# A change to a kernel

A Trainium2 kernel in Tile for eight cores. Each change is traced through the code before it is run; then its result is given, and at the end why.

## The inputs

From the reference program:

~~~python
kernel_name = 'mk_sandwich_d1_jaxref_r2_5a92f1'
~~~

The reference program's inputs, by name, type and shape, before any split over the cores:

~~~text
L0_attn_x: bfloat16 [2, 4096, 512]
L0_attn_W_qkvz: bfloat16 [512, 4096]
L0_attn_W_ba: bfloat16 [512, 16]
L0_attn_conv_w: bfloat16 [3072, 1, 4]
L0_attn_dt_bias: bfloat16 [8]
L0_attn_A_log: bfloat16 [8]
L0_attn_norm_weight: bfloat16 [128]
L0_attn_W_out: bfloat16 [1024, 512]
L0_ffn_weight: bfloat16 [512, 512]
L0_ffn_ln_gamma: bfloat16 [512]
L0_ffn_ln_beta: bfloat16 [512]
~~~

## The kernel

This version passes the check below.

~~~python
import concourse.bass as bass
import concourse.tile as tile
from concourse import mybir
BF = mybir.dt.bfloat16
F32 = mybir.dt.float32
ALU = mybir.AluOpType
ACTF = mybir.ActivationFunctionType
AX = mybir.AxisListType
PSUM = bass.MemoryType.PSUM
MESH = ("core_a", "core_b", "hbm")
GROUPS = [[0, 1, 2, 3, 4, 5, 6, 7]]
P = 128
NR = 8
LEVELS = (2, 4, 8, 16, 32, 64)
def input_shard_spec():
    return {
        "L0_attn_W_qkvz": (None, MESH),
        "L0_attn_W_ba": (None, MESH),
        "L0_attn_dt_bias": (MESH,),
        "L0_attn_A_log": (MESH,),
    }
def kernel(tc, ins, outs):
    nc = tc.nc
    ins = {k: v[tuple(slice(None) for _ in v.shape)] for k, v in ins.items()}
    x = ins["L0_attn_x"].flatten_outer_dims()
    out = outs[0]
    import contextlib
    with contextlib.ExitStack() as es:
        ep = lambda **k: es.enter_context(tc.tile_pool(**k))
        const = ep(name="const", bufs=1)
        big = ep(name="big", bufs=3)
        ln = ep(name="ln", bufs=2)
        un = ep(name="un", bufs=2)
        sc = ep(name="sc", bufs=2)
        po = ep(name="po", bufs=1)
        psA = ep(name="psA", bufs=3, space=PSUM)
        psP = ep(name="psP", bufs=1, space=PSUM)
        psI = ep(name="psI", bufs=2, space=PSUM)
        psS = ep(name="psS", bufs=2, space=PSUM)
        ident = const.tile([P, P], BF, name="ident")
        tri = const.tile([P, P], BF, name="tri")
        low = const.tile([P, P], BF, name="low")
        m1 = const.tile([P, P], BF, name="m1")
        ones = const.tile([P, P], BF, name="ones")
        onesf = const.tile([P, P], F32, name="onesf")
        nhalf = const.tile([P, 16], F32, name="nhalf")
        phalf = const.tile([P, 16], F32, name="phalf")
        nc.vector.memset(ones[:], 1.0)
        nc.vector.memset(onesf[:], 1.0)
        nc.vector.memset(nhalf[:], -0.5)
        nc.vector.memset(phalf[:], 0.5)
        nc.gpsimd.affine_select(ident[:], ones[:], pattern=[[1, P]], compare_op=ALU.is_equal, fill=0.0, base=0, channel_multiplier=-1)
        nc.gpsimd.affine_select(tri[:], ones[:], pattern=[[1, P]], compare_op=ALU.is_ge, fill=0.0, base=0, channel_multiplier=-1)
        nc.gpsimd.affine_select(low[:], ones[:], pattern=[[-1, P]], compare_op=ALU.is_gt, fill=0.0, base=0, channel_multiplier=1)
        nc.vector.memset(m1[:], -1.0)
        maskb = const.tile([P, P], BF, name="maskb")
        nc.gpsimd.memset(maskb[:], 0.0)
        nc.gpsimd.affine_select(maskb[:], maskb[:], pattern=[[1, P]], compare_op=ALU.is_ge, fill=-1e30, base=0, channel_multiplier=-1)
        m1v = m1[:].rearrange("p (n two) -> p n two", two=2)
        nc.gpsimd.affine_select(m1v, m1v, pattern=[[2, 64], [1, 2]], compare_op=ALU.is_equal, fill=0.0, base=-1, channel_multiplier=-1)
        nc.vector.memset(m1v[:, :, 0], 0.0)
        mask = {}
        for b in LEVELS:
            mk = const.tile([P, 64], BF, name=f"mask{b}")
            nc.vector.memset(mk[:], -1.0)
            v = mk[:].rearrange("p (n b) -> p n b", b=b)
            nc.gpsimd.affine_select(v, v, pattern=[[-2 * b, 64 // b], [0, b]], compare_op=ALU.is_ge, fill=0.0, base=-b, channel_multiplier=1)
            nc.gpsimd.affine_select(v, v, pattern=[[2 * b, 64 // b], [0, b]], compare_op=ALU.is_ge, fill=0.0, base=2 * b - 1, channel_multiplier=-1)
            mask[b] = mk
        pid = nc.sync.partition_id()
        row0 = pid * P + (pid // 4) * (4096 - 512)
        wq = const.tile([P, 4, 512], BF, name="wq")
        nc.scalar.dma_start(out=wq[:], in_=ins["L0_attn_W_qkvz"].rearrange("(k p) n -> p k n", p=P))
        wba = const.tile([P, 4, 2], BF, name="wba")
        nc.scalar.dma_start(out=wba[:], in_=ins["L0_attn_W_ba"].rearrange("(k p) n -> p k n", p=P))
        every = {}
        def gather(g):
            xo = ln.tile([P, 512], BF, name="xo")
            nc.sync.dma_start(out=xo[:], in_=x[bass.ds(row0 + g * 512, P), :])
            send = ln.tile([P, 4, P], BF, name="send")
            mv = ln.tile([P, 2], F32, name="mv")
            rs = ln.tile([P, 1], F32, name="rs")
            st = ln.tile([P, 6], F32, name="st")
            nc.vector.bn_stats(st[:], xo[:])
            nc.vector.bn_aggr(mv[:], st[:])
            nc.vector.tensor_scalar(rs[:], mv[:, 1:2], 1e-5, None, op0=ALU.add)
            nc.gpsimd.tensor_tensor(rs[:], rs[:], nhalf[:, :1], op=ALU.pow)
            xn = ln.tile([P, 512], BF, name="xn")
            nc.vector.tensor_scalar(xn[:], xo[:], mv[:, 0:1], rs[:, 0:1], op0=ALU.subtract, op1=ALU.mult)
            pt = psP.tile([P, 4, P], BF, name="pt", tag="p")
            for k in range(4):
                nc.tensor.transpose(pt[:, k, :], xn[:, k * P : (k + 1) * P], ident[:])
            nc.scalar.copy(send[:], pt[:])
            ev = big.tile([P, 8, 4, P], BF, name="every")
            sv = send[:].rearrange("p k t -> p (k t)")
            evv = ev[:].rearrange("p r k t -> p r (k t)")
            with tc.collective(replica_groups=GROUPS, shared_outs=[evv], sems=1, stream="ag") as cc:
                (recv,) = cc.sems
                inc = cc.remote_dma_broadcast_einops(evv, sv, remote_sem=recv, repeat="R p f -> S p R f")
                cc.wait_inc(recv, inc, acquire=[evv])
            every[g] = ev
        gather(0)
        gather(1)
        cwb = const.tile([P, 3, 4], BF, name="cwb")
        pid2 = nc.sync.partition_id()
        for s in range(3):
            nc.sync.dma_start(out=cwb[:, s, :], in_=ins["L0_attn_conv_w"][bass.ds(pid2 * P + s * 1024, P), 0, :])
        cwf = const.tile([P, 3, 4], F32, name="cwf")
        nc.vector.tensor_copy(cwf[:], cwb[:])
        diag = const.tile([P, 3, 4, P], BF, name="diag")
        for s in range(3):
            for j in range(4):
                nc.vector.tensor_scalar(diag[:, s, j, :], ident[:], cwf[:, s, j : j + 1], None, op0=ALU.mult)
        dtb = const.tile([P, 2], BF, name="dtb")
        nc.scalar.dma_start(out=dtb[:, 0:1], in_=ins["L0_attn_dt_bias"].unsqueeze(0).to_broadcast([P, 1]))
        nc.scalar.dma_start(out=dtb[:, 1:2], in_=ins["L0_attn_A_log"].unsqueeze(0).to_broadcast([P, 1]))
        dtf = const.tile([P, 2], F32, name="dtf")
        nc.vector.tensor_copy(dtf[:], dtb[:])
        nea = const.tile([P, 1], F32, name="nea")
        nc.scalar.activation(nea[:], dtf[:, 1:2], ACTF.Exp)
        nc.vector.tensor_scalar(nea[:], nea[:], -1.0, None, op0=ALU.mult)
        wo = const.tile([P, 8, 512], BF, name="wo")
        nc.scalar.dma_start(out=wo[:], in_=ins["L0_attn_W_out"].rearrange("(h p) n -> p h n", p=P))
        nwb = const.tile([P, 1], BF, name="nwb")
        nc.scalar.dma_start(out=nwb[:], in_=ins["L0_attn_norm_weight"].unsqueeze(1))
        nwf = const.tile([P, 1], F32, name="nwf")
        nc.vector.tensor_copy(nwf[:], nwb[:])
        wos = wo
        nc.vector.tensor_scalar(wos[:], wo[:], nwf[:], None, op0=ALU.mult)
        wf = po.tile([P, 4, 512], BF, name="wf", tag="eo", bufs=2)
        nc.scalar.dma_start(out=wf[:], in_=ins["L0_ffn_weight"].rearrange("(k p) n -> p k n", p=P))
        lgb = const.tile([P, 2, 512], BF, name="lgb")
        nc.scalar.dma_start(out=lgb[:, 0, :], in_=ins["L0_ffn_ln_gamma"].unsqueeze(0).to_broadcast([P, 512]))
        nc.scalar.dma_start(out=lgb[:, 1, :], in_=ins["L0_ffn_ln_beta"].unsqueeze(0).to_broadcast([P, 512]))
        wsum = const.tile([P, 1], F32, name="wsum")
        nc.vector.tensor_reduce(wsum[:], wf[:].rearrange("p k n -> p (k n)"), axis=AX.X, op=ALU.add, apply_absolute_value=True)
        pb = psA.tile([P, 1], F32, name="pb", tag="a")
        nc.tensor.matmul(pb[:], lhsT=onesf[:], rhs=wsum[:], start=True, stop=True)
        fbeta = const.tile([P, 1], F32, name="fbeta")
        nc.vector.tensor_scalar(fbeta[:], pb[:], 1.0 / (512 * 512), None, op0=ALU.mult)
        thr = const.tile([P, 2], F32, name="thr")
        nc.vector.tensor_scalar(thr[:, 0:1], fbeta[:], 1e-5, 0.5, op0=ALU.add, op1=ALU.mult)
        nc.vector.tensor_scalar(thr[:, 1:2], fbeta[:], 1e-5, -0.5, op0=ALU.add, op1=ALU.mult)
        fb128 = const.tile([P, 1], F32, name="fb128")
        nc.vector.tensor_scalar(fb128[:], fbeta[:], 1.0 / 128.0, None, op0=ALU.mult)
        wneg = const.tile([P, 4, 512], BF, name="wneg")
        wt = wneg
        nc.vector.tensor_scalar(wneg[:], wf[:], thr[:, 1:2], None, op0=ALU.is_lt)
        nc.vector.scalar_tensor_tensor(wt[:], wf[:], thr[:, 0:1], wneg[:], op0=ALU.is_gt, op1=ALU.subtract)
        Yb = [const.tile([P, 8, P], BF, name=f"Y{b}") for b in LEVELS]
        for t in Yb:
            nc.gpsimd.memset(t[:], 0.0)
        Sf = const.tile([P, 2, P], F32, name="Sf")
        nc.vector.memset(Sf[:], 0.0)
        Sb0 = sc.tile([P, 2, P], BF, name="Sb")
        nc.vector.memset(Sb0[:], 0.0)
        state = {"Sb": Sb0, "silu": None}
        def bc(ap, n=8):
            return ap.unsqueeze(2).to_broadcast([P, n, P])
        def b8(t):
            return t[:].unsqueeze(1).to_broadcast([P, 8, P])
        def scalars(g):
            ev = every[g]
            pba = psA.tile([P, 8, 2], F32, name="pba", tag="a")
            for r in range(8):
                for k in range(4):
                    nc.tensor.matmul(pba[:, r, :], lhsT=ev[:, r, k, :], rhs=wba[:, k, :], start=(k == 0), stop=(k == 3))
            xa = un.tile([P, 8], F32, name="xa")
            nc.vector.tensor_scalar(xa[:], pba[:, :, 1], dtf[:, 0:1], None, op0=ALU.add)
            ab = un.tile([P, 2, 8], F32, name="ab")
            nc.vector.scalar_tensor_tensor(ab[:, 0, :], xa[:], -1.0, xa[:], op0=ALU.mult, op1=ALU.max)
            nc.vector.tensor_copy(ab[:, 1, :], pba[:, :, 0])
            with contextlib.ExitStack() as st:
                if state["silu"] is not None:
                    st.enter_context(tc.issue_after(state["silu"].ins))
                pre_ = nc.scalar.preload_act_table_set("natural_log_exp_and_others")
            with tc.issue_after(pre_.ins):
                nc.scalar.activation(ab[:], ab[:], ACTF.Exp, scale=-1.0)
                lnv = un.tile([P, 8], F32, name="lnv")
                nc.scalar.activation(lnv[:], ab[:, 0, :], ACTF.Ln, bias=1.0)
                beta = un.tile([P, 8], F32, name="beta")
                nc.vector.tensor_scalar(beta[:], ab[:, 1, :], 1.0, None, op0=ALU.add)
                nc.vector.reciprocal(beta[:], beta[:])
                nc.vector.scalar_tensor_tensor(xa[:], xa[:], 0.0, lnv[:], op0=ALU.max, op1=ALU.add)
                gb = un.tile([P, 8], BF, name="gb")
                nc.vector.tensor_scalar(gb[:], xa[:], nea[:], None, op0=ALU.mult)
                pg = psA.tile([P, 3, 8], F32, name="pg", tag="a")
                for q, w in enumerate((tri, low, ones)):
                    nc.tensor.matmul(pg[:, q, :], lhsT=w[:], rhs=gb[:], start=True, stop=True)
                ng = un.tile([P, 8], F32, name="ng")
                nc.vector.tensor_scalar(ng[:], pg[:, 0, :], -1.0, None, op0=ALU.mult)
                eg = un.tile([P, 3, 8], F32, name="eg", bufs=4)
                nc.scalar.activation(eg[:], pg[:], ACTF.Exp)
                neG = un.tile([P, 8], F32, name="neG", bufs=4)
                nc.vector.tensor_scalar(neG[:], eg[:, 0, :], -1.0, None, op0=ALU.mult)
                D = un.tile([P, 8, P], BF, name="D")
                last = None
                for hh in range(2):
                    pd = psA.tile([P, 4, P], F32, name="pd", tag="a")
                    nc.tensor.matmul(pd[:], lhsT=ident[:], rhs=maskb[:].unsqueeze(1).to_broadcast([P, 4, P]), start=True, stop=False)
                    for t in range(4):
                        r = hh * 4 + t
                        nc.tensor.matmul(pd[:, t, :], lhsT=gb[:, r : r + 1].to_broadcast([P, P]), rhs=tri[:], start=False, stop=(t == 3))
                    for t in range(4):
                        r = hh * 4 + t
                        last = nc.scalar.activation(D[:, r, :], pd[:, t, :], ACTF.Exp, bias=ng[:, r : r + 1])
            return dict(beta=beta, D=D, eG=eg[:, 0, :], eR=eg[:, 1, :], eL=eg[:, 2, :], neG=neG[:], last=last)
        prevpj = [None, None]
        def proj(g, d, gate):
            ev = every[g]
            kq = un.tile([P, 8, 2, P], BF, name="kq", bufs=3)
            vT = un.tile([P, 8, P], BF, name="vT", bufs=1)
            zs = un.tile([P, 8, P], BF, name="zs", bufs=3)
            pjs = [un.tile([P, 3, 512], BF, name="pj", tag=f"pj{b}") for b in range(2)]
            for s in (1, 0, 2):
                for b in range(2):
                    r0 = b * 4
                    pj = pjs[b]
                    pp = psA.tile([P, 512], F32, name="pp", tag="a")
                    for k in range(4):
                        nc.tensor.matmul(pp[:], lhsT=wq[:, k, s * P : (s + 1) * P], rhs=ev[:, r0 : r0 + 4, k, :], start=(k == 0), stop=(k == 3))
                    nc.scalar.copy(pj[:, s, :], pp[:])
                for b in range(2):
                    r0 = b * 4
                    pj = pjs[b]
                    pc = psA.tile([P, 512], F32, name="pc", tag="a")
                    for j in (3, 2, 1, 0):
                        m = 3 - j
                        prev = prevpj[b]
                        fin = j == 0
                        nc.tensor.matmul(pc[:, m:512], lhsT=diag[:, s, j, :], rhs=pj[:, s, 0 : 512 - m], start=(j == 3), stop=(fin and prev is None))
                        if m and prev is not None:
                            nc.tensor.matmul(pc[:, 0:m], lhsT=diag[:, s, j, :], rhs=prev[:, s, 512 - m : 512], start=False, stop=fin)
                    dst = vT[:, r0 : r0 + 4, :] if s == 2 else kq[:, r0 : r0 + 4, 1 - s, :]
                    with tc.issue_after(gate.ins):
                        nc.scalar.activation(dst, pc[:].rearrange("p (t c) -> p t c", t=4), ACTF.Silu)
            for b in range(2):
                prevpj[b] = pjs[b]
                pz = psA.tile([P, 4, P], F32, name="pz", tag="a")
                for t in range(4):
                    for k in range(4):
                        nc.tensor.matmul(pz[:, t, :], lhsT=ev[:, b * 4 + t, k, :], rhs=wq[:, k, 384:512], start=(k == 0), stop=(k == 3))
                with tc.issue_after(gate.ins):
                    state["silu"] = nc.scalar.activation(zs[:, b * 4 : b * 4 + 4, :], pz[:], ACTF.Silu)
            sq = un.tile([P, 8, 2, P], BF, name="sq", bufs=1)
            nc.vector.tensor_tensor(sq[:], kq[:], kq[:], op=ALU.mult)
            pn = psA.tile([P, 2, 8], F32, name="pn", tag="a")
            for t in range(8):
                for s in range(2):
                    nc.tensor.matmul(pn[:, s, t : t + 1], lhsT=sq[:, t, s, :], rhs=ones[:, 0:1], start=True, stop=True)
            ke = un.tile([P, 8], F32, name="ke")
            qe = un.tile([P, 8], F32, name="qe", bufs=3)
            nc.vector.tensor_scalar(ke[:], pn[:, 0, :], 1e-6, None, op0=ALU.add)
            nc.vector.tensor_scalar(qe[:], pn[:, 1, :], 1e-6, 128e-6, op0=ALU.add, op1=ALU.mult)
            sk = un.tile([P, 8], F32, name="sk")
            nc.gpsimd.tensor_tensor(sk[:], ke[:], phalf[:, :8], op=ALU.pow)
            cc_ = un.tile([P, 8], F32, name="cc", bufs=3)
            nc.vector.reciprocal(cc_[:], ke[:])
            nc.vector.tensor_tensor(cc_[:], cc_[:], d["beta"][:], op=ALU.mult)
            kd = un.tile([P, 8, P], BF, name="kd", bufs=3)
            vs = un.tile([P, 8, P], BF, name="vs", bufs=3)
            ptk = psA.tile([P, 8, P], BF, name="ptk", tag="a")
            for t in range(8):
                nc.tensor.transpose(ptk[:, t, :], kq[:, t, 0, :], ident[:])
            for t in range(8):
                nc.scalar.activation(kd[:, t, :], ptk[:, t, :], ACTF.Copy, scale=d["eR"][:, t : t + 1])
            A = un.tile([P, 8, P], BF, name="A")
            at = un.tile([P, 8, P], BF, name="at", bufs=3)
            for hh in range(2):
                pk = psA.tile([P, 4, P], F32, name="pk", tag="a")
                for t in range(4):
                    r = hh * 4 + t
                    nc.tensor.matmul(pk[:, t, :], lhsT=kq[:, r, 0, :], rhs=kq[:, r, 0, :], start=True, stop=True)
                for t in range(4):
                    r = hh * 4 + t
                    nc.vector.scalar_tensor_tensor(A[:, r, :], pk[:, t, :], cc_[:, r : r + 1], d["D"][:, r, :], op0=ALU.mult, op1=ALU.mult)
                pq = psA.tile([P, 4, P], F32, name="pq", tag="a")
                for t in range(4):
                    r = hh * 4 + t
                    nc.tensor.matmul(pq[:, t, :], lhsT=kq[:, r, 0, :], rhs=kq[:, r, 1, :], start=True, stop=True)
                nc.vector.tensor_tensor(at[:, hh * 4 : hh * 4 + 4, :], pq[:], d["D"][:, hh * 4 : hh * 4 + 4, :], op=ALU.mult)
            U = un.tile([P, 8, P], BF, name="U", bufs=3)
            nc.vector.tensor_tensor(U[:], A[:], b8(m1), op=ALU.mult)
            nc.vector.tensor_tensor(U[:], U[:], b8(ident), op=ALU.add)
            ptv = psA.tile([P, 8, P], BF, name="ptv", tag="a")
            for t in range(8):
                nc.tensor.transpose(ptv[:, t, :], vT[:, t, :], ident[:])
            for t in range(8):
                nc.scalar.activation(vs[:, t, :], ptv[:, t, :], ACTF.Copy, scale=sk[:, t : t + 1])
            return dict(d, kq=kq, zs=zs, qe=qe, c=cc_, at=at, kd=kd, vs=vs, U=U, A=A)
        def invert(d):
            U, A = d["U"], d["A"]
            T = un.tile([P, 8, P], BF, name="T", bufs=1)
            ptt = psI.tile([P, 8, P], BF, name="ptt", tag="i")
            for t in range(8):
                nc.tensor.transpose(ptt[:, t, :], U[:, t, :], ident[:])
            nc.scalar.copy(T[:], ptt[:])
            for li, bs in enumerate(LEVELS):
                n = 64 // bs
                Y = Yb[li]
                half = lambda ap, o: ap.rearrange("p t (n two c) -> p t n two c", two=2, c=bs)[:, :, :, o, :]
                py = psI.tile([P, 8, n, bs], F32, name="py", tag="i")
                for t in range(8):
                    nc.tensor.matmul(py[:, t], lhsT=A[:, t, :], rhs=half(T[:], 0)[:, t], start=True, stop=True)
                if bs >= 32:
                    for i in range(n):
                        rows = slice((2 * i + 1) * bs, (2 * i + 2) * bs)
                        nc.scalar.mul(half(Y[:], 0)[rows, :, i, :], py[rows, :, i, :], -1.0)
                else:
                  nc.vector.tensor_tensor(half(Y[:], 0), py[:], mask[bs][:].rearrange("p (n c) -> p n c", c=bs).unsqueeze(1).to_broadcast([P, 8, n, bs]), op=ALU.mult)
                pu = psI.tile([P, 8, n, bs], F32, name="pu", tag="i")
                for t in range(8):
                    nc.tensor.matmul(pu[:, t], lhsT=Y[:, t, :], rhs=half(U[:], 1)[:, t], start=True, stop=True)
                if bs != 64:
                    pT = psI.tile([P, 8, n, bs], F32, name="pT", tag="i")
                    nc.tensor.matmul(pT[:], lhsT=ident[:], rhs=half(T[:], 0), start=True, stop=False)
                    for t in range(8):
                        nc.tensor.matmul(pT[:, t], lhsT=U[:, t, :], rhs=half(Y[:], 0)[:, t], start=False, stop=(t == 7))
                    nc.scalar.copy(half(T[:], 0), pT[:])
                if bs == 64:
                    nc.scalar.copy(U[0:64, :, 64:128], pu[0:64, :, 0, :])
                else:
                    nc.vector.tensor_tensor(half(U[:], 1), pu[:], half(U[:], 1), op=ALU.add)
        def scan(d):
            hs = po.tile([P, 8, P], BF, name="hs", bufs=2)
            o = un.tile([P, 8, P], BF, name="o", bufs=1)
            ov = o[:].rearrange("p (b t) c -> p b t c", b=2)
            ssq = un.tile([P, 8], F32, name="ssq")
            for t in range(4):
                Sb = state["Sb"]
                pw = psS.tile([P, 2, 2, P], F32, name="pw", tag="s")
                for b in range(2):
                    for s in range(2):
                        nc.tensor.matmul(pw[:, b, s, :], lhsT=d["kq"][:, b * 4 + t, s, :], rhs=Sb[:, b, :], start=True, stop=True)
                w = sc.tile([P, 2, P], BF, name="w")
                qs = sc.tile([P, 2, P], F32, name="qs")
                for b in range(2):
                    r = b * 4 + t
                    nc.vector.scalar_tensor_tensor(w[:, b, :], pw[:, b, 0, :], d["neG"][:, r : r + 1], d["vs"][:, r, :], op0=ALU.mult, op1=ALU.add)
                for b in range(2):
                    r = b * 4 + t
                    nc.scalar.activation(qs[:, b, :], pw[:, b, 1, :], ACTF.Copy, scale=d["eG"][:, r : r + 1])
                pv = psS.tile([P, 2, P], F32, name="pv", tag="s")
                for b in range(2):
                    nc.tensor.matmul(pv[:, b, :], lhsT=d["U"][:, b * 4 + t, :], rhs=w[:, b, :], start=True, stop=True)
                u = sc.tile([P, 2, P], BF, name="u")
                for b in range(2):
                    r = b * 4 + t
                    nc.scalar.activation(u[:, b, :], pv[:, b, :], ACTF.Copy, scale=d["c"][:, r : r + 1])
                pS = psS.tile([P, 2, 2, P], F32, name="pS", tag="s")
                for b in range(2):
                    nc.tensor.matmul(pS[:, b, 0, :], lhsT=d["kd"][:, b * 4 + t, :], rhs=u[:, b, :], start=True, stop=True)
                for b in range(2):
                    nc.tensor.matmul(pS[:, b, 1, :], lhsT=d["at"][:, b * 4 + t, :], rhs=u[:, b, :], start=True, stop=True)
                nb = sc.tile([P, 2, P], BF, name="Sb")
                for b in range(2):
                    r = b * 4 + t
                    nc.vector.scalar_tensor_tensor(nb[:, b, :], Sf[:, b, :], d["eL"][:, r : r + 1], pS[:, b, 0, :], op0=ALU.mult, op1=ALU.add)
                for b in range(2):
                    r = b * 4 + t
                    nc.vector.scalar_tensor_tensor(Sf[:, b, :], Sf[:, b, :], d["eL"][:, r : r + 1], pS[:, b, 0, :], op0=ALU.mult, op1=ALU.add)
                state["Sb"] = nb
                nc.vector.tensor_tensor(ov[:, :, t, :], pS[:, :, 1, :], qs[:], op=ALU.add)
                for b in range(2):
                    r = b * 4 + t
                    jk = sc.tile([P, P], BF, name="jk")
                    nc.scalar.activation(jk[:], o[:, r, :], ACTF.Square, accum_out=ssq[:, r : r + 1])
            s_ = un.tile([P, 8], F32, name="s_")
            nc.vector.scalar_tensor_tensor(s_[:], ssq[:], 1.0 / 128.0, d["qe"][:], op0=ALU.mult, op1=ALU.add)
            nc.gpsimd.tensor_tensor(s_[:], s_[:], nhalf[:, :8], op=ALU.pow)
            h = un.tile([P, 8, P], BF, name="h", bufs=1)
            for r in range(8):
                nc.vector.scalar_tensor_tensor(h[:, r, :], o[:, r, :], s_[:, r : r + 1], d["zs"][:, r, :], op0=ALU.mult, op1=ALU.mult)
            pth = psS.tile([P, 8, P], BF, name="pth", tag="s")
            for r in range(8):
                nc.tensor.transpose(pth[:, r, :], h[:, r, :], ident[:])
            nc.scalar.copy(hs[:], pth[:])
            return hs
        def exchange(hs):
            hr = po.tile([P, 8, P], BF, name="hr", bufs=2)
            with tc.collective(replica_groups=GROUPS, shared_outs=[hr[:]], sems=1, stream="a2a") as cc:
                (recv,) = cc.sems
                inc = cc.remote_dma_broadcast_einops(hr[:], hs[:], remote_sem=recv, rearrange="R p S f -> S p R f")
                cc.wait_inc(recv, inc, acquire=[hr[:]])
            return hr
        def post(g, hr):
            pa = psP.tile([P, 512], F32, name="pa", tag="p")
            for r in range(8):
                nc.tensor.matmul(pa[:], lhsT=hr[:, r, :], rhs=wos[:, r, :], start=(r == 0), stop=(r == 7))
            st = po.tile([P, 6], F32, name="fst")
            mv = po.tile([P, 3, 2], F32, name="fmv")
            rr = po.tile([P, 8], F32, name="frr")
            nc.vector.bn_stats(st[:], pa[:])
            nc.vector.bn_aggr(mv[:, 0, :], st[:])
            nc.vector.tensor_scalar(rr[:, 0:1], mv[:, 0, 1:2], 1e-5, None, op0=ALU.add)
            nc.gpsimd.tensor_tensor(rr[:, 0:1], rr[:, 0:1], nhalf[:, 0:1], op=ALU.pow)
            x1 = po.tile([P, 512], F32, name="x1")
            xr = po.tile([P, 512], BF, name="xr")
            nc.sync.dma_start(out=xr[:], in_=x[bass.ds(row0 + g * 512, P), :])
            nc.vector.scalar_tensor_tensor(x1[:], pa[:], rr[:, 0:1], xr[:], op0=ALU.mult, op1=ALU.add)
            nc.vector.tensor_tensor(rr[:, 6:7], mv[:, 0, 0:1], rr[:, 0:1], op=ALU.mult)
            st2 = po.tile([P, 6], F32, name="fst2")
            nc.vector.bn_stats(st2[:], x1[:])
            nc.vector.bn_aggr(mv[:, 1, :], st2[:])
            nc.vector.tensor_scalar(rr[:, 1:2], mv[:, 1, 1:2], 1.0 + 1e-3, 1e-8, op0=ALU.mult, op1=ALU.add)
            nc.gpsimd.tensor_tensor(rr[:, 1:2], rr[:, 1:2], nhalf[:, 0:1], op=ALU.pow)
            xn = po.tile([P, 512], F32, name="fxn")
            nc.vector.scalar_tensor_tensor(xn[:], x1[:], mv[:, 1, 0:1], lgb[:, 0, :], op0=ALU.subtract, op1=ALU.mult)
            nc.vector.scalar_tensor_tensor(xn[:], xn[:], rr[:, 1:2], lgb[:, 1, :], op0=ALU.mult, op1=ALU.add)
            nc.vector.tensor_reduce(rr[:, 2:3], xn[:], axis=AX.X, op=ALU.max, apply_absolute_value=True)
            nc.vector.reciprocal(rr[:, 3:4], rr[:, 2:3])
            nc.vector.tensor_scalar(rr[:, 3:4], rr[:, 3:4], 128.0, None, op0=ALU.mult)
            nc.vector.tensor_scalar(rr[:, 4:5], rr[:, 2:3], fb128[:], None, op0=ALU.mult)
            xq = po.tile([P, 512], BF, name="xq")
            nc.vector.tensor_scalar(xn[:], xn[:], rr[:, 3:4], 128.0 - 1e-5, op0=ALU.mult, op1=ALU.min)
            nc.vector.tensor_scalar(xq[:], xn[:], -128.0 + 1e-5, None, op0=ALU.max)
            ptx = psP.tile([P, 4, P], BF, name="ptx", tag="p")
            for k in range(4):
                nc.tensor.transpose(ptx[:, k, :], xq[:, k * P : (k + 1) * P], ident[:])
            xt = po.tile([P, 4, P], BF, name="xt")
            nc.scalar.copy(xt[:], ptx[:])
            py = psP.tile([P, 512], F32, name="pyf", tag="p")
            for k in range(4):
                nc.tensor.matmul(py[:], lhsT=xt[:, k, :], rhs=wt[:, k, :], start=(k == 0), stop=(k == 3))
            st3 = po.tile([P, 6], F32, name="fst3")
            nc.vector.bn_stats(st3[:], py[:])
            nc.vector.bn_aggr(mv[:, 2, :], st3[:])
            nc.vector.tensor_tensor(rr[:, 5:6], rr[:, 4:5], rr[:, 4:5], op=ALU.mult)
            nc.vector.tensor_scalar(rr[:, 5:6], rr[:, 5:6], mv[:, 2, 1:2], 1e-5, op0=ALU.mult, op1=ALU.add)
            nc.gpsimd.tensor_tensor(rr[:, 5:6], rr[:, 5:6], nhalf[:, 0:1], op=ALU.pow)
            nc.vector.tensor_tensor(rr[:, 5:6], rr[:, 5:6], rr[:, 4:5], op=ALU.mult)
            yo = po.tile([P, 512], F32, name="yo", tag="fxn")
            nc.vector.scalar_tensor_tensor(rr[:, 7:8], mv[:, 2, 0:1], rr[:, 5:6], rr[:, 6:7], op0=ALU.mult, op1=ALU.add)
            nc.vector.tensor_scalar(rr[:, 7:8], rr[:, 7:8], -1.0, None, op0=ALU.mult)
            nc.scalar.activation(yo[:], py[:], ACTF.Identity, bias=rr[:, 7:8], scale=rr[:, 5:6])
            ob = po.tile([P, 512], BF, name="ob")
            nc.vector.tensor_tensor(ob[:], yo[:], x1[:], op=ALU.add)
            eo = po.tile([P, 8, 512], BF, name="eo", bufs=2)
            with tc.collective(replica_groups=GROUPS, shared_outs=[eo[:]], sems=1, stream="out") as cc:
                (recv,) = cc.sems
                inc = cc.remote_dma_broadcast_einops(eo[:], ob[:], remote_sem=recv, repeat="R p f -> S p R f")
                cc.wait_inc(recv, inc, acquire=[eo[:]])
            for b in range(2):
                nc.sync.dma_start(out=out[b, g * 512 : (g + 1) * 512, :].rearrange("(r p) c -> p r c", p=P), in_=eo[:, b * 4 : b * 4 + 4, :])
        data = {}
        hsend = {}
        pre = {0: scalars(0)}
        for step in range(NR + 3):
            if 2 <= step + 2 < NR:
                gather(step + 2)
            if step >= 3:
                post(step - 3, hsend.pop(step - 3))
            if 2 <= step < NR + 2:
                hs = scan(data.pop(step - 2))
                hsend[step - 2] = exchange(hs)
            if step + 1 < NR:
                d1 = scalars(step + 1)
            if 1 <= step <= NR:
                invert(data[step - 1])
            if step < NR:
                data[step] = proj(step, pre.pop(step), d1["last"])
            if step + 1 < NR:
                pre[step + 1] = d1
~~~

## The check

Each version is built for the chip and then run in the instruction-level simulator with its race detector on. The run must end, and the outputs must be finite and agree with the reference within bounds. A version can fail by a data race, a semaphore race, a deadlock, NaN or inf, wrong values, a read of memory that it has not written, or a refusal by the build. The simulator fills memory that was never written with NaN and refuses most reads of bytes that still belong to an earlier tile. Tile gives a tile its slot at its first write; tiles of one tag take their slots in the order in which the code first writes them, while other ready work may be reordered; a deadlock over slots is found when the kernel is built.

## Change 1, to the kernel above

~~~diff
--- before.py
+++ after.py
@@ -33,10 +33,12 @@
         un = ep(name="un", bufs=2)
         sc = ep(name="sc", bufs=2)
         po = ep(name="po", bufs=1)
-        psA = ep(name="psA", bufs=3, space=PSUM)
+        psA = ep(name="psA", bufs=2, space=PSUM)
+        psC = ep(name="psC", bufs=1, space=PSUM)
         psP = ep(name="psP", bufs=1, space=PSUM)
         psI = ep(name="psI", bufs=2, space=PSUM)
-        psS = ep(name="psS", bufs=2, space=PSUM)
+        psS = ep(name="psS", bufs=1, space=PSUM)
+        psO = ep(name="psO", bufs=1, space=PSUM)
         ident = const.tile([P, P], BF, name="ident")
         tri = const.tile([P, P], BF, name="tri")
         low = const.tile([P, P], BF, name="low")
@@ -155,13 +157,13 @@
         Sb0 = sc.tile([P, 2, P], BF, name="Sb")
         nc.vector.memset(Sb0[:], 0.0)
         state = {"Sb": Sb0, "silu": None}
-        def bc(ap, n=8):
-            return ap.unsqueeze(2).to_broadcast([P, n, P])
+        def after(inst):
+            return contextlib.nullcontext() if inst is None else tc.issue_after(inst.ins)
         def b8(t):
             return t[:].unsqueeze(1).to_broadcast([P, 8, P])
         def scalars(g):
             ev = every[g]
-            pba = psA.tile([P, 8, 2], F32, name="pba", tag="a")
+            pba = psC.tile([P, 8, 2], F32, name="pba", tag="c")
             for r in range(8):
                 for k in range(4):
                     nc.tensor.matmul(pba[:, r, :], lhsT=ev[:, r, k, :], rhs=wba[:, k, :], start=(k == 0), stop=(k == 3))
@@ -184,7 +186,7 @@
                 nc.vector.scalar_tensor_tensor(xa[:], xa[:], 0.0, lnv[:], op0=ALU.max, op1=ALU.add)
                 gb = un.tile([P, 8], BF, name="gb")
                 nc.vector.tensor_scalar(gb[:], xa[:], nea[:], None, op0=ALU.mult)
-                pg = psA.tile([P, 3, 8], F32, name="pg", tag="a")
+                pg = psC.tile([P, 3, 8], F32, name="pg", tag="c")
                 for q, w in enumerate((tri, low, ones)):
                     nc.tensor.matmul(pg[:, q, :], lhsT=w[:], rhs=gb[:], start=True, stop=True)
                 ng = un.tile([P, 8], F32, name="ng")
@@ -194,21 +196,25 @@
                 neG = un.tile([P, 8], F32, name="neG", bufs=4)
                 nc.vector.tensor_scalar(neG[:], eg[:, 0, :], -1.0, None, op0=ALU.mult)
                 D = un.tile([P, 8, P], BF, name="D")
+                EG = un.tile([P, 8, P], BF, name="EG")
                 last = None
                 for hh in range(2):
-                    pd = psA.tile([P, 4, P], F32, name="pd", tag="a")
-                    nc.tensor.matmul(pd[:], lhsT=ident[:], rhs=maskb[:].unsqueeze(1).to_broadcast([P, 4, P]), start=True, stop=False)
+                    pd = psC.tile([P, 4, P], F32, name="pd", tag="c")
                     for t in range(4):
                         r = hh * 4 + t
-                        nc.tensor.matmul(pd[:, t, :], lhsT=gb[:, r : r + 1].to_broadcast([P, P]), rhs=tri[:], start=False, stop=(t == 3))
+                        with after(first if t else None):
+                            mm = nc.tensor.matmul(pd[:, t, :], lhsT=gb[:, r : r + 1].to_broadcast([P, P]), rhs=tri[:], start=(t == 0), stop=True, skip_group_check=True)
+                        first = first if t else mm
+                    nc.scalar.activation(EG[:, hh * 4 : hh * 4 + 4, :], pd[:], ACTF.Exp)
+                    nc.tensor.matmul(pd[:], lhsT=ident[:], rhs=maskb[:].unsqueeze(1).to_broadcast([P, 4, P]), start=False, stop=True, skip_group_check=True)
                     for t in range(4):
                         r = hh * 4 + t
                         last = nc.scalar.activation(D[:, r, :], pd[:, t, :], ACTF.Exp, bias=ng[:, r : r + 1])
-            return dict(beta=beta, D=D, eG=eg[:, 0, :], eR=eg[:, 1, :], eL=eg[:, 2, :], neG=neG[:], last=last)
+            return dict(beta=beta, D=D, EG=EG, eG=eg[:, 0, :], eR=eg[:, 1, :], eL=eg[:, 2, :], neG=neG[:], last=last)
         prevpj = [None, None]
         def proj(g, d, gate):
             ev = every[g]
-            kq = un.tile([P, 8, 2, P], BF, name="kq", bufs=3)
+            kq = un.tile([P, 8, 2, P], BF, name="kq")
             vT = un.tile([P, 8, P], BF, name="vT", bufs=1)
             zs = un.tile([P, 8, P], BF, name="zs", bufs=3)
             pjs = [un.tile([P, 3, 512], BF, name="pj", tag=f"pj{b}") for b in range(2)]
@@ -242,52 +248,60 @@
                         nc.tensor.matmul(pz[:, t, :], lhsT=ev[:, b * 4 + t, k, :], rhs=wq[:, k, 384:512], start=(k == 0), stop=(k == 3))
                 with tc.issue_after(gate.ins):
                     state["silu"] = nc.scalar.activation(zs[:, b * 4 : b * 4 + 4, :], pz[:], ACTF.Silu)
-            sq = un.tile([P, 8, 2, P], BF, name="sq", bufs=1)
-            nc.vector.tensor_tensor(sq[:], kq[:], kq[:], op=ALU.mult)
-            pn = psA.tile([P, 2, 8], F32, name="pn", tag="a")
-            for t in range(8):
-                for s in range(2):
-                    nc.tensor.matmul(pn[:, s, t : t + 1], lhsT=sq[:, t, s, :], rhs=ones[:, 0:1], start=True, stop=True)
-            ke = un.tile([P, 8], F32, name="ke")
-            qe = un.tile([P, 8], F32, name="qe", bufs=3)
-            nc.vector.tensor_scalar(ke[:], pn[:, 0, :], 1e-6, None, op0=ALU.add)
-            nc.vector.tensor_scalar(qe[:], pn[:, 1, :], 1e-6, 128e-6, op0=ALU.add, op1=ALU.mult)
-            sk = un.tile([P, 8], F32, name="sk")
-            nc.gpsimd.tensor_tensor(sk[:], ke[:], phalf[:, :8], op=ALU.pow)
-            cc_ = un.tile([P, 8], F32, name="cc", bufs=3)
-            nc.vector.reciprocal(cc_[:], ke[:])
-            nc.vector.tensor_tensor(cc_[:], cc_[:], d["beta"][:], op=ALU.mult)
+            D = d["D"]
+            sq = un.tile([P, 2, 8, P], BF, name="sq", bufs=1)
+            nn = []
+            for s in range(2):
+                nc.vector.tensor_tensor(sq[:, s], kq[:, :, s, :], kq[:, :, s, :], op=ALU.mult)
+                pn = psA.tile([P, 8], F32, name="pn", tag="a")
+                for t in range(8):
+                    nc.tensor.matmul(pn[:, t : t + 1], lhsT=sq[:, s, t, :], rhs=ones[:, 0:1], start=True, stop=True)
+                e = un.tile([P, 8], F32, name=("ke", "qe")[s], bufs=3)
+                if s == 0:
+                    nc.vector.tensor_scalar(e[:], pn[:], 1e-6, None, op0=ALU.add)
+                    cc_ = un.tile([P, 8], F32, name="cc")
+                    nc.vector.reciprocal(cc_[:], e[:])
+                    nc.vector.tensor_tensor(cc_[:], cc_[:], d["beta"][:], op=ALU.mult)
+                    ec = un.tile([P, 8], F32, name="ec")
+                    nc.vector.tensor_tensor(ec[:], cc_[:], d["eR"], op=ALU.mult)
+                    sk = un.tile([P, 8], F32, name="sk")
+                    nc.gpsimd.tensor_tensor(sk[:], e[:], phalf[:, :8], op=ALU.pow)
+                    for r in range(8):
+                        nc.vector.tensor_scalar(D[:, r, :], D[:, r, :], cc_[:, r : r + 1], None, op0=ALU.mult)
+                else:
+                    nc.vector.tensor_scalar(e[:], pn[:], 1e-6, 128e-6, op0=ALU.add, op1=ALU.mult)
+                    qe = e
+            kt = un.tile([P, 8, P], BF, name="kt")
             kd = un.tile([P, 8, P], BF, name="kd", bufs=3)
             vs = un.tile([P, 8, P], BF, name="vs", bufs=3)
             ptk = psA.tile([P, 8, P], BF, name="ptk", tag="a")
             for t in range(8):
                 nc.tensor.transpose(ptk[:, t, :], kq[:, t, 0, :], ident[:])
-            for t in range(8):
-                nc.scalar.activation(kd[:, t, :], ptk[:, t, :], ACTF.Copy, scale=d["eR"][:, t : t + 1])
+            nc.scalar.copy(kt[:], ptk[:])
             A = un.tile([P, 8, P], BF, name="A")
             at = un.tile([P, 8, P], BF, name="at", bufs=3)
-            for hh in range(2):
-                pk = psA.tile([P, 4, P], F32, name="pk", tag="a")
-                for t in range(4):
-                    r = hh * 4 + t
-                    nc.tensor.matmul(pk[:, t, :], lhsT=kq[:, r, 0, :], rhs=kq[:, r, 0, :], start=True, stop=True)
-                for t in range(4):
-                    r = hh * 4 + t
-                    nc.vector.scalar_tensor_tensor(A[:, r, :], pk[:, t, :], cc_[:, r : r + 1], d["D"][:, r, :], op0=ALU.mult, op1=ALU.mult)
-                pq = psA.tile([P, 4, P], F32, name="pq", tag="a")
-                for t in range(4):
-                    r = hh * 4 + t
-                    nc.tensor.matmul(pq[:, t, :], lhsT=kq[:, r, 0, :], rhs=kq[:, r, 1, :], start=True, stop=True)
-                nc.vector.tensor_tensor(at[:, hh * 4 : hh * 4 + 4, :], pq[:], d["D"][:, hh * 4 : hh * 4 + 4, :], op=ALU.mult)
             U = un.tile([P, 8, P], BF, name="U", bufs=3)
-            nc.vector.tensor_tensor(U[:], A[:], b8(m1), op=ALU.mult)
-            nc.vector.tensor_tensor(U[:], U[:], b8(ident), op=ALU.add)
+            for s, dst in ((0, A), (1, at)):
+                for hh in range(2):
+                    sl = slice(hh * 4, hh * 4 + 4)
+                    pk = psA.tile([P, 4, P], F32, name="pk", tag="a")
+                    for t in range(4):
+                        r = hh * 4 + t
+                        nc.tensor.matmul(pk[:, t, :], lhsT=kq[:, r, 0, :], rhs=kq[:, r, s, :], start=True, stop=True)
+                    nc.vector.tensor_tensor(dst[:, sl, :], pk[:], D[:, sl, :], op=ALU.mult)
+                if s == 0:
+                    nc.vector.tensor_tensor(U[:], A[:], b8(m1), op=ALU.mult)
+                    nc.vector.tensor_tensor(U[:], U[:], b8(ident), op=ALU.add)
+            qg = un.tile([P, 8, P], BF, name="qg", bufs=3)
+            nc.vector.tensor_tensor(qg[:], kq[:, :, 1, :], d["EG"][:], op=ALU.mult)
+            for t in range(8):
+                nc.vector.tensor_scalar(kd[:, t, :], kt[:, t, :], ec[:, t : t + 1], None, op0=ALU.mult)
             ptv = psA.tile([P, 8, P], BF, name="ptv", tag="a")
             for t in range(8):
                 nc.tensor.transpose(ptv[:, t, :], vT[:, t, :], ident[:])
             for t in range(8):
                 nc.scalar.activation(vs[:, t, :], ptv[:, t, :], ACTF.Copy, scale=sk[:, t : t + 1])
-            return dict(d, kq=kq, zs=zs, qe=qe, c=cc_, at=at, kd=kd, vs=vs, U=U, A=A)
+            return dict(d, zs=zs, qe=qe, at=at, kd=kd, vs=vs, U=U, A=A, kt=kt, qg=qg)
         def invert(d):
             U, A = d["U"], d["A"]
             T = un.tile([P, 8, P], BF, name="T", bufs=1)
@@ -321,60 +335,71 @@
                     nc.scalar.copy(U[0:64, :, 64:128], pu[0:64, :, 0, :])
                 else:
                     nc.vector.tensor_tensor(half(U[:], 1), pu[:], half(U[:], 1), op=ALU.add)
+            U2 = un.tile([P, 8, P], BF, name="U2", bufs=1)
+            kc = un.tile([P, 8, P], BF, name="kc")
+            for t in range(8):
+                nc.vector.tensor_scalar(U2[:, t, :], U[:, t, :], d["neG"][:, t : t + 1], None, op0=ALU.mult)
+            for hh in range(2):
+                pkc = psI.tile([P, 4, P], F32, name="pkc", tag="i")
+                for t in range(4):
+                    r = hh * 4 + t
+                    nc.tensor.matmul(pkc[:, t, :], lhsT=d["kt"][:, r, :], rhs=U2[:, r, :], start=True, stop=True)
+                nc.scalar.copy(kc[:, hh * 4 : hh * 4 + 4, :], pkc[:])
+            d["kc"] = kc
         def scan(d):
             hs = po.tile([P, 8, P], BF, name="hs", bufs=2)
-            o = un.tile([P, 8, P], BF, name="o", bufs=1)
-            ov = o[:].rearrange("p (b t) c -> p b t c", b=2)
+            h = un.tile([P, 8, P], BF, name="h", bufs=1)
+            hv = h[:].rearrange("p (b t) c -> p t b c", b=2)
+            zv = d["zs"][:].rearrange("p (b t) c -> p t b c", b=2)
             ssq = un.tile([P, 8], F32, name="ssq")
             for t in range(4):
                 Sb = state["Sb"]
-                pw = psS.tile([P, 2, 2, P], F32, name="pw", tag="s")
-                for b in range(2):
-                    for s in range(2):
-                        nc.tensor.matmul(pw[:, b, s, :], lhsT=d["kq"][:, b * 4 + t, s, :], rhs=Sb[:, b, :], start=True, stop=True)
-                w = sc.tile([P, 2, P], BF, name="w")
-                qs = sc.tile([P, 2, P], F32, name="qs")
+                W = psS.tile([P, 2, 2, P], F32, name="W", tag="s")
+                first = nc.tensor.matmul(W[:, 0, 0, :], lhsT=d["U"][:, t, :], rhs=d["vs"][:, t, :], start=True, stop=False, skip_group_check=True)
+                with after(first):
+                    nc.tensor.matmul(W[:, 0, 1, :], lhsT=d["U"][:, 4 + t, :], rhs=d["vs"][:, 4 + t, :], start=False, stop=False, skip_group_check=True)
+                    for b in range(2):
+                        nc.tensor.matmul(W[:, 0, b, :], lhsT=d["kc"][:, b * 4 + t, :], rhs=Sb[:, b, :], start=False, stop=True, skip_group_check=True)
+                y = sc.tile([P, 2, P], BF, name="y")
+                nc.scalar.copy(y[:], W[:, 0])
+                for b in range(2):
+                    nc.tensor.matmul(W[:, 1, b, :], lhsT=d["kd"][:, b * 4 + t, :], rhs=y[:, b, :], start=False, stop=True, skip_group_check=True)
+                nb = sc.tile([P, 2, P], BF, name="Sb")
                 for b in range(2):
                     r = b * 4 + t
-                    nc.vector.scalar_tensor_tensor(w[:, b, :], pw[:, b, 0, :], d["neG"][:, r : r + 1], d["vs"][:, r, :], op0=ALU.mult, op1=ALU.add)
+                    nc.vector.scalar_tensor_tensor(nb[:, b, :], Sf[:, b, :], d["eL"][:, r : r + 1], W[:, 1, b, :], op0=ALU.mult, op1=ALU.add)
                 for b in range(2):
                     r = b * 4 + t
-                    nc.scalar.activation(qs[:, b, :], pw[:, b, 1, :], ACTF.Copy, scale=d["eG"][:, r : r + 1])
-                pv = psS.tile([P, 2, P], F32, name="pv", tag="s")
-                for b in range(2):
-                    nc.tensor.matmul(pv[:, b, :], lhsT=d["U"][:, b * 4 + t, :], rhs=w[:, b, :], start=True, stop=True)
-                u = sc.tile([P, 2, P], BF, name="u")
-                for b in range(2):
-                    r = b * 4 + t
-                    nc.scalar.activation(u[:, b, :], pv[:, b, :], ACTF.Copy, scale=d["c"][:, r : r + 1])
-                pS = psS.tile([P, 2, 2, P], F32, name="pS", tag="s")
-                for b in range(2):
-                    nc.tensor.matmul(pS[:, b, 0, :], lhsT=d["kd"][:, b * 4 + t, :], rhs=u[:, b, :], start=True, stop=True)
-                for b in range(2):
-                    nc.tensor.matmul(pS[:, b, 1, :], lhsT=d["at"][:, b * 4 + t, :], rhs=u[:, b, :], start=True, stop=True)
-                nb = sc.tile([P, 2, P], BF, name="Sb")
-                for b in range(2):
-                    r = b * 4 + t
-                    nc.vector.scalar_tensor_tensor(nb[:, b, :], Sf[:, b, :], d["eL"][:, r : r + 1], pS[:, b, 0, :], op0=ALU.mult, op1=ALU.add)
-                for b in range(2):
-                    r = b * 4 + t
-                    nc.vector.scalar_tensor_tensor(Sf[:, b, :], Sf[:, b, :], d["eL"][:, r : r + 1], pS[:, b, 0, :], op0=ALU.mult, op1=ALU.add)
+                    nc.vector.scalar_tensor_tensor(Sf[:, b, :], Sf[:, b, :], d["eL"][:, r : r + 1], W[:, 1, b, :], op0=ALU.mult, op1=ALU.add)
                 state["Sb"] = nb
-                nc.vector.tensor_tensor(ov[:, :, t, :], pS[:, :, 1, :], qs[:], op=ALU.add)
-                for b in range(2):
-                    r = b * 4 + t
-                    jk = sc.tile([P, P], BF, name="jk")
-                    nc.scalar.activation(jk[:], o[:, r, :], ACTF.Square, accum_out=ssq[:, r : r + 1])
+                t2 = t % 2
+                if t2 == 0:
+                    O = psO.tile([P, 2, 2, P], F32, name="O", tag="o")
+                for b in range(2):
+                    with after(ofirst if t2 or b else None):
+                        mm = nc.tensor.matmul(O[:, t2, b, :], lhsT=d["qg"][:, b * 4 + t, :], rhs=Sb[:, b, :], start=(t2 == 0 and b == 0), stop=False, skip_group_check=True)
+                    if t2 == 0 and b == 0:
+                        ofirst = mm
+                    with after(ofirst):
+                        nc.tensor.matmul(O[:, t2, b, :], lhsT=d["at"][:, b * 4 + t, :], rhs=y[:, b, :], start=False, stop=True, skip_group_check=True)
+                if t2 == 1:
+                    for tt in (t - 1, t):
+                        for b in range(2):
+                            r = b * 4 + tt
+                            jk = sc.tile([P, P], BF, name="jk")
+                            nc.scalar.activation(jk[:], O[:, tt % 2, b, :], ACTF.Square, accum_out=ssq[:, r : r + 1])
+                    nc.vector.tensor_tensor(hv[:, t - 1 : t + 1], O[:], zv[:, t - 1 : t + 1], op=ALU.mult)
             s_ = un.tile([P, 8], F32, name="s_")
             nc.vector.scalar_tensor_tensor(s_[:], ssq[:], 1.0 / 128.0, d["qe"][:], op0=ALU.mult, op1=ALU.add)
             nc.gpsimd.tensor_tensor(s_[:], s_[:], nhalf[:, :8], op=ALU.pow)
-            h = un.tile([P, 8, P], BF, name="h", bufs=1)
+            ds_ = un.tile([P, 8, P], BF, name="ds_", bufs=1)
             for r in range(8):
-                nc.vector.scalar_tensor_tensor(h[:, r, :], o[:, r, :], s_[:, r : r + 1], d["zs"][:, r, :], op0=ALU.mult, op1=ALU.mult)
-            pth = psS.tile([P, 8, P], BF, name="pth", tag="s")
-            for r in range(8):
-                nc.tensor.transpose(pth[:, r, :], h[:, r, :], ident[:])
-            nc.scalar.copy(hs[:], pth[:])
+                nc.vector.tensor_scalar(ds_[:, r, :], ident[:], s_[:, r : r + 1], None, op0=ALU.mult)
+            for b in range(2):
+                pth = psO.tile([P, 4, P], F32, name="pth", tag="o")
+                for t in range(4):
+                    nc.tensor.matmul(pth[:, t, :], lhsT=h[:, b * 4 + t, :], rhs=ds_[:, b * 4 + t, :], start=True, stop=True)
+                nc.scalar.copy(hs[:, b * 4 : b * 4 + 4, :], pth[:])
             return hs
         def exchange(hs):
             hr = po.tile([P, 8, P], BF, name="hr", bufs=2)
~~~

### Trace

1. Hunks in order.
- Pools: psA 3→2 slots, psS 2→1, new psC (tag "c") and psO (tag "o") with one slot each.
- `bc` goes and `after` comes.
- `scalars`: pba, pg and pd move to tag "c"; the mask matmul moves after the four G matmuls; new `EG`.
- `proj`: kq 3→2 slots; D is scaled in place by `cc_`; pn is split in two; new kt, qg, ec; kd is scaled on VectorE; A and at come from one loop.
- `invert`: new U2, kc and pkc (tag "i").
- `scan`: W replaces pw/pv/pS, O is shared by two chunks, y replaces u, and h is normalised through diagonal `ds_`.

2. PSUM space. 2+1+1+2+1+1 = 8 banks, the whole of PSUM. W and O are [P,2,2,P] F32 = 2048 bytes; pd, pkc and the new pth are [P,4,P] F32 = 2048. Each fits its bank exactly.

3. SBUF space in bytes per partition.
- const about 38176; big 24576; ln 6336.
- un about 93632 with EG 4096, kt 4096, qg 6144, kc 4096, U2 2048 and ds_ 2048 included, kq at 8192 and o gone.
- sc 2560; po about 32928.
- The sum is about 198208, against roughly 212992 usable. The slack is about 14 KiB, so space does not refuse it.

4. Names. Does anything still call `bc`? No printed line does. `contextlib` is imported in `kernel`, so `after(None)` works. `first if t else None` does not touch `first` at t=0, and `ofirst if t2 or b else None` does not touch `ofirst` at t2=0, b=0. Scan's keys are U, vs, kc, kd, eL, qg, at, zs, qe: the proj dict or the inherited `d` has all but kc, and `d["kc"] = kc` in `invert` mutates the same dict at step g+1, before `data.pop` at g+2. Tiles named by expression take their tag from the name, as `mask{b}` in the one-slot const pool must, so ke and qe are separate tags.

5. pd written-bits. t=0 has `start=True`, which clears the whole bank's bits and overwrites columns 0–127. t=1..3 have `start=False` under `after(first)`, so they come later on TensorE and overwrite clear columns. Could t=1 run before the clear, and be added to later? `issue_after` puts it behind, and the Trainium skill's TensorE page says matmuls start and complete in program order. All 512 columns then have set bits. EG reads pd; the mask matmul overwrites bytes EG reads, so Tile orders it after that read. With bits set it adds 0 or -1e30, giving the same sum as before, so `D` is 0 below the diagonal and no inf arises.

6. EG's value. `lhsT=gb[:, r:r+1].to_broadcast` puts G_j on all partitions, so EG[d,r,j] = exp(G_j). `qg = q[d,j]*EG` matches kq's layout [d, token]. The old term was exp(G_j)·(q_j S); the new `qg`ᵀ Sb equals it.

7. Algebra of c. D[i,j] gains c_i, a per-partition scalar. A = kk·D·c as before. `at` now carries c_i, and `ec = cc_*eR` puts c_i in kd, so y needs no c. The old u = c·Uᵀw is replaced by y = Uᵀw. The in-place D writes precede both loops that read D, and Tile's RAW tracking orders them. This agrees.

8. kc. U2[i,j] = neG_i·U[i,j]; pkc = matmul(lhsT=kt[i,d], U2[i,j]) gives [d,j]. kcᵀSb is Σ_i U[i,j]·neG_i·(k_i S), exactly the old first term pushed through U. U2 is written after the bs=64 copy into U, by RAW.

9. W in scan, t=0. U·vs for b=0 starts the bank; b=1 follows by `after(first)` and overwrites. The kc matmuls add over the same columns, being both WAW-ordered and behind `first`. y copies W[:,0]. The kd matmuls into W[:,1,b] carry `start=False` with no `after`; what stops an early issue? They read y, which reads W[:,0], so they follow `first`, and their clear bits give an overwrite. Nothing in this bank starts again before the next W, which waits for the slot. At t=3 the lines are the same.

10. O. At t=0, b=0 the qg matmul starts; every later matmul on O is inside `after(ofirst)`. t=1 reuses the tile: O[:,1,b] has clear bits, overwritten by whichever of qg or at comes first and added to by the other. t=2 takes a new O after the Squares and the `hv` multiply release the old one; its start clears afresh. All four blocks are written before `O[:]` is read.

11. Bank conflicts. Can the kd matmul for b=1 write W while VectorE reads b=0? The accesses are in one tile, and Tile serialises two engines on one bank within a tensor. The Squares (ScalarE) and `hv` (VectorE) both read O, and the same rule separates them. No semaphore is hand-made in the diff.

12. Slot deadlocks. Tag "c": pba is read by xa and ab before gb feeds pg; pg is read by ng and eg; pd0 ends before pd1. None waits on a later tile. Tag "a" with two slots: pc's Silu waits on `gate`, D's last Exp, whose own PSUM tiles are now all in psC, so the gate needs no psA tile that comes after pc. Tag "s": W(t+1) needs W(t)'s reads, which need y and kd but not O. Tag "o": O, O, pth, pth in code order, pth needing only h and s_ from earlier Os. Tag "i": pkc precedes the next `ptt`.

13. SBUF lifetimes. kq(g) dies within proj(g), so two slots suffice. kt(g) is read in invert at step g+1, and kt(g+2) is written at g+2. kc(g) is read in scan at g+2, written before invert(g+1). qg with three slots spans g to g+2. EG(g+2) is first written at step g+1, before proj(g+1) in code, and takes EG(g)'s slot, whose reader was proj(g). No cycle.

14. Operands. `hv` has one PSUM input and one SBUF. GpSimd's pow uses only SBUF. `pth` is a matmul with bf16 operands and F32 output, [c, token] = h·s, as the transpose gave. The views "p t b c" match O's [t2, b]. Nesting `issue_after` within `pre_`'s block and the flag `skip_group_check` rest on unprinted builder code.

15. Precision. qg, kc, ds_ and the unnormalised h are rounded to bf16 where some terms were F32; each adds about 2⁻⁹ relative. v and kS now cancel after separate roundings. Would that exceed the bound? The bound is not printed; bf16 rounding was already present in w, u and A.

16. Weighing. No certain fault was found. The riskiest new access is W[:,1,b] with `start=False`, closed by `nc.scalar.copy(y[:], W[:, 0])`, whose result the kd matmuls read. Leftover risk is accuracy and builder details. The forecast is a pass.

Verdict before the run: it passes the check (chance of passing: 83 in 100).

### Result

The version passed the check.

## Why change 1 passed

A near version produced NaN or inf:

~~~text
concourse.bass_interp.WorkerFailure: Worker process crashed during simulation: 1 (exit code 1), 2 (exit code 1), 3 (exit code 1), 4 (exit code 1), 5 (exit code 1), 6 (exit code 1), 7 (exit code 1), 8 (exit code 1)
Worker 1 raised bass_rust.NonfiniteError: dt.float32@pd_361_set:[[512, 128], [1, 128]]_acted has 4371 nonfinite elements, 26.678466796875%
(The other workers' errors are in this exception's `raised`, and on stderr.)
~~~

From that version to this one (the hunks that bear on the fault; 2 others are left out):

~~~diff
--- before.py
+++ after.py
@@ -158,6 +158,6 @@
         nc.vector.memset(Sb0[:], 0.0)
         state = {"Sb": Sb0, "silu": None}
-        def bc(ap, n=8):
-            return ap.unsqueeze(2).to_broadcast([P, n, P])
+        def after(inst):
+            return contextlib.nullcontext() if inst is None else tc.issue_after(inst.ins)
         def b8(t):
             return t[:].unsqueeze(1).to_broadcast([P, 8, P])
@@ -203,5 +203,7 @@
                     for t in range(4):
                         r = hh * 4 + t
-                        nc.tensor.matmul(pd[:, t, :], lhsT=gb[:, r : r + 1].to_broadcast([P, P]), rhs=tri[:], start=True, stop=True)
+                        with after(first if t else None):
+                            mm = nc.tensor.matmul(pd[:, t, :], lhsT=gb[:, r : r + 1].to_broadcast([P, P]), rhs=tri[:], start=(t == 0), stop=True, skip_group_check=True)
+                        first = first if t else mm
                     nc.scalar.activation(EG[:, hh * 4 : hh * 4 + 4, :], pd[:], ACTF.Exp)
                     nc.tensor.matmul(pd[:], lhsT=ident[:], rhs=maskb[:].unsqueeze(1).to_broadcast([P, 4, P]), start=False, stop=True, skip_group_check=True)
~~~

The deciding rule is in the Trainium skill's PSUM page: a matmul with `start=True` clears the written-bits, not the data, of its whole 2 KiB bank, and a later one with `start=False` overwrites where a bit is clear. `pd` fills one bank.

In the near version all four G matmuls used `start=True`. The last one cleared the other three blocks' bits. `EG` still read correct sums, but the mask matmul with `start=False` then replaced G in those three blocks and added only in the last. There, `D`'s Exp received mask plus `ng` instead of mask plus G plus `ng`. On and above the diagonal that is exp of `ng`, which is -G, positive, and beyond F32's range once it passes about 88.

The message fits: it names `pd`, activated as 128 by 128, and 4371 of 16384 is 26.678%. It is also 93·94/2, exactly the entries on and above the diagonal in rows 35 to 127, as expected when -G grows down the rows. It does not print the input values.

This version keeps every G block with `start=(t == 0)`, and `with after(first if t else None)` keeps the other blocks' matmuls behind the one clear. All bits are set when the mask arrives, so it adds. The earlier kernel was safe because its whole-bank mask matmul came first with `start=True`, and the G matmuls added to it.

The trace in hindsight. The forecast was right. One clause of step 12 is false, without changing its conclusion: W(t)'s reads do depend on O. The `nb` written from W(t) takes the slot of the `Sb` read at t-1, so it waits for the qg matmuls of t-1 into O, and those wait for O's slot; these waits all point to earlier work, so no cycle forms. Step 5 decided it: one clear at t=0, `issue_after` on t=1..3, then a mask that finds set bits in all 512 columns; the near version cleared four times there, and that broke it. Recounted, step 2 gives 8 banks and step 3 gives 198208 bytes with about 14,600 to spare. Step 14 rested on unprinted builder code for nested `issue_after` and `skip_group_check`; step 15 rested on an unprinted bound. The simulator pass settles both for the tool and for these inputs. A chip run is not shown.

To carry over. When a change moves a `start=False` matmul that must add onto several groups after them, and those groups share one PSUM bank and its quadrants, check that only the first of them in issue order has `start=True`, since each further start clears the bits of the blocks already written.
